# A change to a kernel

A Trainium2 kernel in raw Bass. Each change is traced through the code before it is run; then its result is given, and at the end why.

## The inputs

From the reference program:

~~~python
kernel_name = 'mk_hybrid_d1_jaxref_r8_1a0f43'
~~~

The reference program's inputs, by name, type and shape:

~~~text
L0_attn_a_x: float32 [2, 1024, 256]
L0_attn_a_Wq: float32 [256, 256]
L0_attn_a_Wk: float32 [256, 256]
L0_attn_a_Wv: float32 [256, 256]
L0_attn_a_Wo: float32 [256, 256]
L0_attn_b_attn_norm_w: float32 [256]
L0_attn_b_Wq: float32 [256, 256]
L0_attn_b_Wk: float32 [256, 256]
L0_attn_b_Wv: float32 [256, 256]
L0_attn_b_conv_q: float32 [256, 4]
L0_attn_b_conv_k: float32 [256, 4]
L0_attn_b_conv_v: float32 [256, 4]
L0_attn_b_Wbeta: float32 [32, 256]
L0_attn_b_out_norm_w: float32 [256]
L0_attn_b_Wout: float32 [256, 256]
L0_attn_b_mlp_norm_w: float32 [256]
L0_attn_b_Wgate: float32 [704, 256]
L0_attn_b_Wup: float32 [704, 256]
L0_attn_b_Wdown: float32 [256, 704]
L0_ffn_w_up_q: int32 [1024, 256]
L0_ffn_w_up_scale: float32 [1024, 4]
L0_ffn_b_up: float32 [1024]
L0_ffn_w_up_lora_a: float32 [256, 16]
L0_ffn_w_up_lora_b: float32 [16, 1024]
L0_ffn_w_down_q: int32 [256, 1024]
L0_ffn_w_down_scale: float32 [256, 16]
L0_ffn_b_down: float32 [256]
L0_ffn_w_down_lora_a: float32 [1024, 16]
L0_ffn_w_down_lora_b: float32 [16, 256]
~~~

## The kernel

This version passes the check below. Parts that the changes do not touch are left out, as marked.

~~~python
import concourse.bass as bass
from concourse import mybir
from contextlib import ExitStack
F32 = mybir.dt.float32
BF16 = mybir.dt.bfloat16
I32 = mybir.dt.int32
ACT = mybir.ActivationFunctionType
ALU = mybir.AluOpType
AX = mybir.AxisListType
B, T, D = 2, 1024, 256
H, DK = 32, 8
W = 128
NB = T // W
BT = B * W
KT = D // 128
HH = D // 128
HPH = H // HH
FF = 1024
FT = FF // 128
RANK = 16
QBLK = 64
INTER = 704
IT = (INTER + 127) // 128
TAPS = 4
C = 4
NC_ = W // C
VH = 2
VR = DK // VH
PAIRS_K = [(i, j) for j in range(C - 1) for i in range(j + 1, C)]
KV = DK + VR
PAIRS_Q = [(i, j) for i in range(C) for j in range(i + 1)]
NPK, NPQ = len(PAIRS_K), len(PAIRS_Q)
# ... lines 33 to 35 left out
SROWS = DK * len(PIECE_PAIRS)
MROW = SROWS
PADROW = SROWS + 3
BIG = 1e30
LOG_EXP_SET = "natural_log_exp_and_others"
SILU_SET = "silu_and_others"
LN_EPS, RMS_EPS, L2_MIN2 = 1e-5, 1e-6, 1e-24
HALF = FT // 2
SUB = 32
# ... lines 45 to 57 stand in the diff
    with ExitStack() as ctx:
        def sb(name, shape, dt=F32):
            return ctx.enter_context(nc.sbuf_tensor(name, shape, dt))
        def sem(name):
            return ctx.enter_context(nc.semaphore(name))
# ... lines 63 to 84 left out
        wdown_b = sb("wdown_b", [128, IT, D])
# ... lines 86 to 88 left out
        w_dn = sb("w_dn", [128, FT, D])
# ... lines 90 to 99 left out
        rstd = sb("rstd", [128, B])
# ... lines 101 to 113 left out
        hid_c = sb("hid_c", [128, HALF, BT])
        sqk = sb("sqk", [128, 2, HH * BT])
        conv = sb("conv", [128, 3, HH * BT])
# ... lines 117 to 119 left out
        q_stack = sb("q_stack", [128, RING, HPH, W], BF16)
# ... lines 121 to 125 left out
        m_rows = sb("m_rows", [3 * HPH, 2, W], BF16)
# ... lines 127 to 142 left out
        lane_buf = sb("lane_buf", [128, NC_ * VR * C * (DK + 1)])
# ... lines 144 to 146 left out
        state = sb("state", [128, NC_ + 1, VR, DK, C + 1])
        out_terms = lane_buf[:, 0:VR * W // 2 * (DK + C)].rearrange("p (v c i e) -> p v c i e", v=VR, i=C, e=DK + C)
# ... lines 149 to 151 left out
        gate = probs[:, 0].rearrange("p (i t) -> p i t", i=2)
        bank = [ctx.enter_context(nc.psum_tensor(f"bank{i}", [128, 512], F32)) for i in range(8)]
        score_bank = (bank[3], bank[4])
        late_bank = (bank[4], bank[7])
# ... lines 156 to 193 left out
        pieces_out = sem("pieces_out")
# ... lines 195 to 202 left out
        m_copied = sem("m_copied")
        m_in = [sem(f"m_in{r}") for r in range(RING)]
# ... lines 205 to 255 left out
        act_ready = sem("act_ready")
        mlp_done = sem("mlp_done")
# ... lines 258 to 264 stand in the diff
        inner = [(i, min(128, INTER - 128 * i)) for i in range(IT)]
        N_UNITS = B * H // 2
# ... lines 267 to 295 left out
        block = ctx.enter_context(nc.Block())
        def terms_of(engine, cs, steps=range(C)):
# ... lines 298 to 305 stand in the diff
                    u_l[:, cs].rearrange("p c v j -> p v c j"), ALU.mult)
            return last
        def x2(n):
# ... lines 309 to 318 stand in the diff
            return (n * NG + g) // RING + 1
        @block.sync
        def _(sp):
            def load_x(n):
                if n >= 2:
                    sp.wait_ge(turned, n * 3 - 3)
                sp.dma_start(x_next, x_v[n:n + 1].rearrange("n p b d -> (n p) b d")).then_inc(x_loaded, 16)
            def load_residual(n):
                sp.wait_ge(x_used, n + 1)
                sp.dma_start(x_in[:], x_v[n:n + 1].rearrange("n p b d -> (n p) b d")).then_inc(x_again, 16)
            def load_stacks(n, g):
                b, hh = divmod(g, HH)
                r = slot(n, g)
                sp.dma_start(q_stack[MROW:MROW + 3, r], a["zero_rows"]).then_inc(stacks_in[r], 16)
# ... lines 333 to 344 left out
            def load_pad(n, r):
                sp.dma_start(k_stack[PADROW:PADROW + 1, r],
                             a["pad_row"][:, n * W:(n + 2) * W].rearrange("a (o t) -> a o t", o=1)
                             .broadcast_to([1, HPH, 2 * W])).then_inc(pad_in[r], 16)
            def next_stacks(n, g):
                sp.wait_ge(scores2, (n * NG + g - RING + 1) * UPG)
# ... lines 351 to 353 left out
            def pieces_to_dram(n):
                sp.wait_ge(piece3, n * 2 + 2)
                for p in range(3):
                    sp.dma_start(q_pieces[n, p].rearrange("h b p t -> p (h b) t"),
                                 pieces[:, 0, p, :].rearrange("p (a t) -> p a t", t=W)).then_inc(pieces_out, 16)
# ... lines 359 to 364 stand in the diff
                             o_l.rearrange("p v c i -> p (v c i)")).then_inc(o_out, 16)
            def outputs_in(n):
                sp.wait_ge(o_out, n * 16 + 16)
                for hh in range(HH):
                    sp.dma_start(o_t[:, hh], lane_o[:, hh].rearrange("b p t -> p b t")).then_inc(o_in, 16)
            def to_lanes_dma(n, after_c):
# ... lines 371 to 375 left out
                sp.wait_ge(silu_ready, n * 3 + 3)
                out(2, lane_v)
                sp.wait_ge(unit_ready, n * 2 + 1)
                out(0, lane_q)
                sp.wait_ge(unit_ready, n * 2 + 2)
                out(1, lane_k)
                sp.wait_ge(lanes_out, n * 96 + 96)
                if after_c:
                    sp.wait_ge(wout_done, n)
                def into(src, dst):
                    sp.dma_start(dst[:].rearrange("p k t -> p (k t)"),
                                 src.rearrange("b hh (h o d) t -> (b hh h) o (d t)", o=1, d=DK)
                                 .broadcast_to([B * H, VH, DK * W])).then_inc(lanes_in, 16)
                into(lane_k, k_l)
                sp.dma_start(v_l.rearrange("p k t -> p (k t)"),
                             lane_v.rearrange("b hh (h v) t -> (b hh h) (v t)", v=VR)).then_inc(lanes_in, 16)
                into(lane_q, q_l)
            def body(t, scan=True, tail=True, following=True, front=True):
# ... lines 394 to 396 left out
                if front:
# ... lines 398 to 410 stand in the diff
                    to_lanes_dma(n, scan)
                if tail:
                    sp.wait_ge(out_ready, t)
                    sp.dma_start(out_v[t - 1:t].rearrange("n p b d -> (n p) b d"), x2(t - 1)
                                 ).then_inc(out_stored, 16)
            for dst, src in early:
                sp.dma_start(dst, src).then_inc(early_in, 16)
            load_x(0)
            for dst, src in consts:
                sp.dma_start(dst, src).then_inc(consts_in, 16)
            sp.wait_ge(zeroed, 1)
            for p in range(3):
                sp.dma_start(k_pieces[0, p, :, :, :, 0].rearrange("h b p t -> p (h b) t"),
                             q_stack[:, 0, 0:HH * B, :]).then_inc(pad_out, 16)
            for dst, src in plain:
                sp.dma_start(dst, src).then_inc(weights_in, 16)
            for i, m in inner:
                sp.dma_start(wdown_b[0:m, i, :], a["wdown_b"][128 * i:128 * i + m, :]).then_inc(weights_in, 16)
            load_residual(0)
            pieces_to_dram(0)
            sp.wait_ge(pieces_out, 144)
            sp.wait_ge(pad_out, 48)
            sp.wait_ge(stack_init, 2)
            for g in range(RING):
                load_stacks(0, g)
# ... lines 436 to 441 stand in the diff
                body(t)
            body(NB - 2, front=False)
            body(NB - 1, following=False, front=False)
            body(NB, scan=False, following=False, front=False)
            sp.wait_ge(out_stored, 16 * NB)
        @block.gpsimd
        def _(pool):
            pool.memset(q_stack[:], 0.0).then_inc(zeroed, 1)
# ... lines 450 to 455 left out
            pool.memset(state[:, NC_], 0.0).then_inc(zeroed, 1)
# ... lines 457 to 472 left out
            def residual(n):
                pool.wait_ge(y_ready, n + 1)
                pool.tensor_tensor(x2(n), x2(n), z(n), ALU.add).then_inc(xy_ready, 1)
# ... lines 476 to 480 left out
            def pair_rows(n):
                pool.wait_ge(pairs_copied, n + 1)
                at = NPK
                for i in range(C):
                    last = pool.tensor_copy(mm_[:, i, 0:i + 1, :], pair_l[:, at:at + i + 1, :])
                    at += i + 1
# ... lines 487 to 507 stand in the diff
            for t in range(1, NB - 1):
                body(t)
            body(NB - 1, following=False)
            body(NB, scan=False, following=False)
        @block.scalar
        def _(act):
            nc.scalar.preload_act_table_set(LOG_EXP_SET)
            act.dma_start(qk_staged, a["wqkv_a"][:, 0:2 * D].rearrange("(k p) n -> p k n", p=128)).then_inc(early_in, 16)
# ... lines 516 to 539 left out
            def norm_next(n):
                act.wait_ge(vars_next, n + 1)
                rsqrt(rstd[:], mv[:, :, 1], lnv[:], 0, 1.0).then_inc(rstd_next, 1)
# ... lines 543 to 551 left out
            def turn_c(n, k):
                act.wait_ge(turned_c, n * 2 + k)
                act.copy(feat_c[:].rearrange("p k b t -> p (k b t)"), bank[7][:]).then_inc(feat_c_ready, 1)
# ... lines 555 to 566 left out
            def values_out(n):
                act.wait_ge(qkv_done, n * 3 + 3)
                for b in range(B):
                    last = act.copy(v_ext[:, b, 1, :, 0:DK],
                                    bank[6][:, b * D:(b + 1) * D].rearrange("p (h d) -> p h d", d=DK))
                last.then_inc(v_done, 1)
# ... lines 573 to 584 stand in the diff
                               scale=float(DK) ** -0.5).then_inc(exp_done, 1)
            def out_rows(n, g):
                act.wait_ge(pv_done, n * NG + g + 1)
# ... lines 588 to 601 stand in the diff
                        if u == NEXT_AT["queries"]:
                            piece_first(n + 1, 0, after_p)
                        if u == NEXT_AT["keys"]:
                            piece_first(n + 1, 1, after_p)
                        for s in range(2):
                            if u == NEXT_AT["second"] + s:
                                piece_second(n + 1, s)
                            if u == NEXT_AT["third"] + s:
# ... lines 610 to 622 stand in the diff
                act.wait_ge(hid_done, n * FT + i + 1)
                act.activation(hid[:, i, :], bank[1 + i % 2][:, 0:BT], ACT.Relu,
                               bias=b_up[:, i:i + 1]).then_inc(hid_ready, 1)
            def norms_z(n):
# ... lines 627 to 630 left out
                rsqrt(rstd[:], lnv[:], lnt[:], 1, 1.0 / D).then_inc(sq_rstd, 1)
# ... lines 632 to 644 left out
            def silu_twice(n, s):
                act.wait_ge(conv_ready, n * 3 + s + 1)
                done(act.activation(conv[:, s], conv[:, s], ACT.Silu))
                act.activation(conv[:, s], conv[:, s], ACT.Silu).then_inc(silu_ready, 1)
                if s < 2:
                    act.wait_ge(silu_ready, n * 3 + s + 1)
                    act.activation(sqk[:, s], conv[:, s], ACT.Square).then_inc(sq_ready, 1)
            def l2_norms(n):
                for s in range(2):
                    act.wait_ge(ss_done, n * 2 + s + 1)
                    done(act.activation(sqk[:, s], bank[1 + s][:], ACT.Relu, bias=eps[:, 2:3]))
                    done(act.activation(sqk[:, s], sqk[:, s], ACT.Ln, bias=eps[:, 3:4]))
                    act.activation(sqk[:, s], sqk[:, s], ACT.Exp, scale=-0.5).then_inc(rn_ready, 1)
            def pairs_out(n):
                act.wait_ge(pairs_done, n + 1)
                act.copy(pair_l.rearrange("p a c -> p (a c)"), bank[6][:]).then_inc(pairs_copied, 1)
            def output_squares(n):
                act.wait_ge(o_in, n * 32 + 32)
                act.activation(o_n, o_t, ACT.Square).then_inc(osq_ready, 1)
            def output_rstd(n):
                act.wait_ge(oss_done, n + 1)
                rsqrt(rs_o[:], bank[6][:, 0:BT], rs_o[:], 1, 1.0 / D).then_inc(ors_ready, 1)
            def y_stats(n):
                act.wait_ge(y_ready, n + 1)
                for b in range(B):
                    done(act.activation(sq[:], z(n)[:, b], ACT.Square, accum_out=lnv_y[:, b:b + 1]))
                rsqrt(rstd_y[:], lnv_y[:], lnt_y[:], 1, 1.0 / D).then_inc(rstd_y_ready, 1)
            def y_scale(n):
                act.wait_ge(rstd_y_ready, n + 1)
                act.wait_ge(o_turned, min(n + 3, NB) * NG)
                for b in range(B):
                    last = act.activation(tok_c[:, b], z(n)[:, b], ACT.Copy, scale=rstd_y[:, b:b + 1])
                last.then_inc(tok_c_ready, 1)
            def gate_of(n, i):
                m = inner[i][1]
                act.wait_ge(gu_done, n * IT + i + 1)
                if i >= 2:
                    act.wait_ge(act_ready, n * IT + i - 1)
                act.activation(gate[0:m, i % 2], late_bank[i % 2][0:m, 0:BT], ACT.Silu).then_inc(gate_ready, 1)
            def norm_c(n):
                act.wait_ge(var_c_ready, n + 1)
# ... lines 686 to 709 stand in the diff
                    gate_of(s, 2)
# ... lines 711 to 720 left out
                if following:
                    norms_z(n)
                    turn_a(n, 3)
# ... lines 724 to 731 stand in the diff
                    raw_of(n, 2)
                    if scan:
# ... lines 734 to 762 stand in the diff
            for k in range(KT):
                last = act.copy(wqkv_a[:, k, 0:2 * D].rearrange("p (a d h) -> p a d h", d=DK, h=HPH),
                                qk_staged[:, k].rearrange("p (a h d) -> p a d h", d=DK, h=HPH))
# ... lines 766 to 775 left out
            values_out(0)
# ... lines 777 to 782 stand in the diff
            for t in range(1, NB - 2):
                body(t)
            body(NB - 2, front=False)
            body(NB - 1, following=False, front=False)
            body(NB, scan=False, following=False, front=False)
        MAX_AT = {}
# ... lines 789 to 797 stand in the diff
            def mark(ins):
# ... lines 799 to 824 left out
            def norm_next_vars(n):
                dve.wait_ge(x_loaded, n * 16 + 16)
                variance(x_next, stats, mv, vars_next)
            def norm_next_apply(n):
                subtract_scale(x_next, tok_next, mv, rstd, rstd_next, n + 1).then_inc(tok_next_ready, 1)
# ... lines 830 to 835 left out
            def max_piece(n, g, step, before):
# ... lines 837 to 848 left out
            def max_pieces(n, g):
                before = None
                for step in range(4):
                    before = max_piece(n, g, step, before)
# ... lines 853 to 912 left out
            def products(n, hh):
# ... lines 914 to 917 left out
                at = 0
# ... lines 919 to 929 left out
            def til_first(n):
                dve.wait_ge(lanes_in, n * 48 + 48)
                dve.wait_ge(beta_ready, n + 1)
                for src, width, lo in ((k_l, DK, 0), (v_l, VR, DK)):
                    last = dve.scalar_tensor_tensor(
                        out=til[:, :, :, lo:lo + width].rearrange("p c i k -> p k (c i)"), in0=src[:], scalar=-1.0,
                        in1=beta_l[:].rearrange("p (o t) -> p o t", o=1).broadcast_to([128, width, W]),
                        op0=ALU.mult, op1=ALU.mult)
                mark(last)
            def pair_scale(n):
                dve.wait_ge(pairs_copied, n + 1)
                bc = beta_l[:].rearrange("p (c i) -> p i c", i=C)
                at = 0
                for j in range(C - 1):
                    m = C - 1 - j
                    last = dve.scalar_tensor_tensor(out=pair_l[:, at:at + m, :], in0=pair_l[:, at:at + m, :], scalar=-1.0,
                                                    in1=bc[:, j + 1:C], op0=ALU.mult, op1=ALU.mult)
                    at += m
                mark(last)
                done(dve.tensor_copy(state[:, 0, :, :, C], state[:, NC_, :, :, C]))
            def til_column(n, j):
                m = C - 1 - j
                at = PAIRS_K.index((j + 1, j))
                g = pair_l[:, at:at + m, :].rearrange("p i (c o) -> p c i o", o=1).broadcast_to([128, NC_, m, KV])
                done(dve.tensor_tensor(tmp_til[:, :, 0:m], g, til[:, :, j:j + 1].broadcast_to([128, NC_, m, KV]), ALU.mult))
                last = dve.tensor_tensor(til[:, :, j + 1:C], til[:, :, j + 1:C], tmp_til[:, :, 0:m], ALU.add)
                if j == C - 2:
                    mark(last)
                    dve.wait_ge(vstep, steps)
                    dve.nop().then_inc(tm_ready, 1)
                else:
                    done(last)
# ... lines 962 to 968 stand in the diff
                        max_unit(n + dn, u)
                if at in OUT_AT:
                    out_scale(n, OUT_AT[at])
                return before
            def scan(n, lo, hi, following, front):
# ... lines 974 to 978 left out
                for c in range(lo, hi):
                    at = mark(dve.tensor_tensor(
# ... lines 981 to 986 left out
                    at = mark(dve.tensor_reduce(u_l[:, c], first[:, c], AX.X, ALU.add))
# ... lines 988 to 990 left out
                    at = mark(dve.tensor_tensor(
# ... lines 992 to 997 left out
                    at = mark(dve.tensor_reduce(state[:, c + 1, :, :, C], state[:, c], AX.X, ALU.add))
# ... lines 999 to 1004 left out
            def reduce_terms(half):
                cs = slice(half * NC_ // 2, (half + 1) * NC_ // 2)
# ... lines 1007 to 1011 left out
            def second_terms(i, before):
                if i == 0:
                    dve.wait_ge(vstep, before)
                return mark(terms_of(dve, slice(NC_ // 2, NC_), range(i, i + 1)))
            def second_sums(before):
                dve.wait_ge(vstep, before)
                reduce_terms(1).then_inc(o_ready, 1)
            def output_norm(n):
                dve.wait_ge(ors_ready, n + 1)
                dve.wait_ge(oss_done, n + 1)
                for hh in range(HH):
                    last = dve.scalar_tensor_tensor(out=o_n[:, hh].rearrange("p b t -> p (b t)"),
                                                    in0=o_t[:, hh].rearrange("p b t -> p (b t)"), scalar=-1.0,
                                                    in1=rs_o[:], op0=ALU.mult, op1=ALU.mult)
                last.then_inc(on_ready, 1)
            def y_of(n):
                dve.wait_ge(wout_done, n + 1)
                dve.tensor_tensor(flat2(z(n)), bank[6][:], flat2(z(n)), ALU.add).then_inc(y_ready, 1)
# ... lines 1030 to 1038 stand in the diff
                dve.wait_ge(xy_ready, n + 1)
                done(dve.tensor_tensor(flat2(x2(n)), bank[5][:], flat2(x2(n)), ALU.add))
                variance(x2(n), stats_c, mv_c, var_c_ready)
            def third_apply(n):
                subtract_scale(x2(n), tok_c, mv_c, rstd_c, rstd_c_ready, n + 1).then_inc(tok_c_ready, 1)
            def result(n):
                dve.wait_ge(ffn_c_done, n + 1)
                dve.wait_ge(x3b_ready, n + 1)
                dve.tensor_tensor(flat2(x2(n)), bank[5][:], flat2(x2(n)), ALU.add).then_inc(out_ready, 1)
            def body(t, has_scan=True, tail=True, following=True, front=True):
# ... lines 1049 to 1064 stand in the diff
                    other = None
# ... lines 1066 to 1072 stand in the diff
                    out_scale(n, 3)
                    dve.wait_ge(o_scaled, n * 4 + 4)
# ... lines 1075 to 1093 left out
                if has_scan:
                    step = first_sums(t)
                if tail:
                    act_of(s, 2)
                for i in range(C):
                    if has_scan:
                        step = second_terms(i, step)
# ... lines 1101 to 1110 left out
                    z_of(n)
                if front:
# ... lines 1113 to 1139 stand in the diff
            dve.nop().then_inc(x_used, 1)
            dve.wait_ge(early_in, 16 * (len(early) + 2))
            norm_next_vars(0)
            dve.tensor_scalar(nidentb[:], ident[:], -1.0, None, ALU.mult).then_inc(nident_ready, 1)
            norm_next_apply(0)
# ... lines 1145 to 1147 left out
            dve.tensor_scalar(q_stack[:], q_stack[:], stack_cols[:, 0:1], None, ALU.add).then_inc(stack_init, 1)
# ... lines 1149 to 1168 left out
            dve.wait_ge(weights_in, 16 * (len(plain) + IT))
            for k in range(KT):
                for w, i in ((wqkv_b[:, k], 0), (wbeta[:, k], 0), (wout_b[:, k], 1), (wgu[:, k], 2)):
                    last = dve.tensor_scalar(w, w, norm_w[:, i, k:k + 1], None, ALU.mult)
            last.then_inc(weights_scaled, 1)
            for g in range(DONE_EARLY):
# ... lines 1175 to 1180 stand in the diff
            for t in range(1, NB - 2):
                body(t)
            body(NB - 2, front=False)
# ... lines 1184 to 1186 left out
        def _(pe):
            f = feat[:].rearrange("p k b t -> p k (b t)")
            fc = feat_c[:].rearrange("p k b t -> p k (b t)")
            def turn(src, dst_bank):
                for k in range(KT):
                    for b in range(B):
                        at = (k * B + b) * W
                        last = pe.transpose(dst_bank[:, at:at + W], src[:, b, k * 128:(k + 1) * 128], ident[:])
                return last
            def turn_a(n, k):
                pe.wait_ge(tok_ready, n * 3 + k)
                turn(tok, bank[0]).then_inc(turned, 1)
                pe.wait_ge(feat_ready, n * 3 + k)
            def turn_next(n):
                pe.wait_ge(tok_next_ready, n + 1)
                turn(tok_next, bank[7]).then_inc(turned_next, 1)
            def turn_c(n, k):
                pe.wait_ge(tok_c_ready, n * 2 + k)
                turn(tok_c, bank[7]).then_inc(turned_c, 1)
            def to_tokens(dst, src, w, tiles):
                for b in range(B):
                    for k, m in tiles:
# ... lines 1209 to 1220 stand in the diff
                    pe.wait_ge(feat_next, n + 1)
                    if n >= 2:
                        pe.wait_ge(pairs_copied, n - 1)
                for hh in range(HH):
                    for k in range(KT):
                        last = pe.matmul(bank[6 + s][:, hh * BT:(hh + 1) * BT],
                                         wqkv_a[:, k, s * D + hh * 128:s * D + (hh + 1) * 128],
                                         fc[:, k], start=(hh == 0 and k == 0), stop=(k == KT - 1),
                                         skip_group_check=True)
                last.then_inc(qkv_done, 1)
            def leave_out(n, s, j, piece, rest):
                pe.wait_ge(piece, n * 2 + s + 1)
                pe.matmul(bank[6 + s][:], nidentb[:], pieces[:, s, j], start=False, stop=True,
                          skip_group_check=True).then_inc(rest, 1)
# ... lines 1235 to 1266 left out
            def turn_max(n, g):
                pe.wait_ge(mpieces_ready, n * NG + g + 1)
                if n or g:
                    pe.wait_ge(m_copied, n * NG + g)
                if g == DONE_EARLY and n + 1 < NB:
                    pe.wait_ge(piece3, n * 2 + 4)
                pe.transpose(max_bank[0:3 * HPH, 0:W], mpieces[:, g].rearrange("p j h -> p (j h)"),
                             identb[:]).then_inc(m_turned, 1)
            def scores(n, u):
                g, v = divmod(u, UPG)
                r = slot(n, g)
# ... lines 1278 to 1284 stand in the diff
                pe.matmul(pb[:], identb[:], tri_mask[:].rearrange("p (o t) -> p o t", o=1)
                          .broadcast_to([128, 2, 2 * W]), start=True, stop=False, skip_group_check=True)
                for hp in range(2):
                    for kb in range(2):
                        at = (hp * 2 + kb) * W
                        last = pe.matmul(pb[:, at:at + W], k_stack[:, r, 2 * v + hp, kb * W:(kb + 1) * W],
                                         q_stack[:, r, 2 * v + hp, :], start=False, stop=True,
                                         skip_group_check=True)
                last.then_inc(scores2, 1)
            def values(n, u):
                g, v = divmod(u, UPG)
                pe.wait_ge(exp_done, n * N_UNITS + u + 1)
                if v == 0 and g:
                    pe.wait_ge(o_copied, n * NG + g)
# ... lines 1299 to 1307 left out
            def turn_out(n, g):
                pe.wait_ge(o_copied, n * NG + g + 1)
                if g:
                    pe.wait_ge(o_scaled, n * NG + g)
# ... lines 1312 to 1314 left out
            def attention(n, after_p, front):
                pe.wait_ge(v_done, n + 1)
                for u in range(N_UNITS + 1):
                    dn, *vs = PASS1.get(u, (2,))
                    if dn == 0 or dn == 1 and front:
                        for v in vs:
# ... lines 1321 to 1328 stand in the diff
                        if u == NEXT_AT["queries"]:
                            queries_keys(n + 1, 0)
                        if u == NEXT_AT["keys"]:
                            queries_keys(n + 1, 1)
                        for s in range(2):
                            if u == NEXT_AT["second"] - 1 + s:
                                leave_out(n + 1, s, 0, piece1, rest1)
                            if u == NEXT_AT["third"] - 1 + s:
# ... lines 1337 to 1342 stand in the diff
                        values(n, u - 1)
# ... lines 1344 to 1353 left out
                turn(tok, bank[0]).then_inc(turned, 1)
# ... lines 1355 to 1361 stand in the diff
                    pe.wait_ge(max_done, (n + 1) * N_UNITS + 2 * UPG)
# ... lines 1363 to 1366 left out
            def ffn_up(n, i):
                if i >= 2:
                    pe.wait_ge(hid_ready, n * FT + i - 1)
                for k in range(KT):
                    last = pe.matmul(bank[1 + i % 2][:, 0:BT], w_up[:, k, i * 128:(i + 1) * 128],
                                     f[:, k], start=(k == 0), stop=(k == KT - 1))
                last.then_inc(hid_done, 1)
# ... lines 1374 to 1380 stand in the diff
                    for k in range(KT):
                        last = pe.matmul(bank[4][b * H * VH:(b + 1) * H * VH, 0:W], wbeta[:, k, :], feat[:, k, b, :],
                                         start=(k == 0), stop=(k == KT - 1))
                last.then_inc(projb_done, 1)
# ... lines 1385 to 1394 left out
            def square_sums(n):
                for s in range(2):
                    pe.wait_ge(raw_ready, n * 3 + s + 1)
                    pe.wait_ge(sq_ready, n * 2 + s + 1)
                    pe.matmul(bank[1 + s][:], head_sum[:], sqk[:, s], start=True, stop=True).then_inc(ss_done, 1)
            def pairs(n):
                if n:
                    pe.wait_ge(y_ready, n)
                for hh in range(HH):
                    pe.wait_ge(prod_ready, n * HH + hh + 1)
                    for b in range(B):
                        g = b * HH + hh
                        last = pe.matmul(bank[6][:], to_lanes[:, g], prodk[:, hh, b].rearrange("p a c -> p (a c)"),
                                         start=(hh == 0 and b == 0), stop=(hh == HH - 1 and b == B - 1))
                last.then_inc(pairs_done, 1)
# ... lines 1410 to 1417 left out
            def output_product(n):
                pe.wait_ge(on_ready, n + 1)
                pe.wait_ge(ors_ready, n + 1)
                to_tokens(bank[6], o_n.rearrange("p k b t -> p k (b t)"), wout_b,
                          [(k, 128) for k in range(KT)]).then_inc(wout_done, 1)
            def gate_up(n, i):
# ... lines 1424 to 1426 left out
                if i >= 2:
                    pe.wait_ge(act_ready, n * IT + i - 1)
                for g in range(2):
                    for k in range(KT):
                        last = pe.matmul(late_bank[i % 2][0:m, g * BT:(g + 1) * BT],
                                         wgu[:, k, g * INTER + 128 * i:g * INTER + 128 * i + m],
                                         fc[:, k], start=(k == 0), stop=(k == KT - 1))
# ... lines 1434 to 1440 stand in the diff
                        pe.wait_ge(feat_c_ready, n * 2 + 2)
                        if following:
                            pe.wait_ge(beta_exp, n + 3)
                    if i >= 2:
                        pe.wait_ge(hid_c_ready, n * FT + i - 1)
                    for k in range(KT):
# ... lines 1447 to 1463 stand in the diff
                    for i in range(3):
# ... lines 1465 to 1475 left out
                    ffn_down(n)
# ... lines 1477 to 1505 stand in the diff
            pe.wait_ge(early_in, 16 * (len(early) + 2))
# ... lines 1507 to 1603 left out
~~~

## The check

Each version is built for the chip and then run in the instruction-level simulator with its race detector on. The run must end, and the outputs must be finite and agree with the reference within bounds. A version can fail by a data race, a semaphore race, a deadlock, NaN or inf, wrong values, a read of memory that it has not written, or a refusal by the build. The simulator fills memory that was never written with NaN and refuses most reads of bytes that still belong to an earlier tile.

## Change 1, to the kernel above

~~~diff
--- before.py
+++ after.py
@@ -45,13 +45,13 @@
 SPAN = W + SUB
 VE = DK + 1
 RING = 3
-BEGIN = 8
-PASS1 = {14: (0, 0, 1), 15: (0, 2, 3), 16: (0, 4, 5), 17: (0, 6, 7)}
-PASS1.update({25 + v: (1, v) for v in range(8)})
+BEGIN = 5
+PASS1 = {13: (0, 0, 1), 14: (0, 2, 3), 15: (0, 4, 5), 16: (0, 6, 7)}
+PASS1.update({20 + v: (1, v) for v in range(8)})
 DONE_EARLY = 3
-NEXT_AT = {"rstd": 3, "turn": 6, "queries": 8, "keys": 9, "second": 11, "third": 13}
-PAIRS_AT = 4
-TURN_AT = 20
+NEXT_AT = {"turn": 1, "queries": 3, "keys": 4, "second": 6, "third": 8}
+TURN_AT = 19
+TURN_NEXT_AT = 30
 UPG = HPH // 2
 NG = B * HH
 def layer_program(nc, a):
@@ -258,7 +258,6 @@
         x3b_ready = sem("x3b_ready")
         hid_c_done = sem("hid_c_done")
         hid_c_ready = sem("hid_c_ready")
-        ffn_c_half = sem("ffn_c_half")
         ffn_c_done = sem("ffn_c_done")
         out_ready = sem("out_ready")
         out_stored = sem("out_stored")
@@ -298,8 +297,13 @@
             qc = q_l[:].rearrange("p k (c i) -> p i c k", i=C)
             n_c = cs.stop - cs.start
             for i in steps:
-                for v in range(VR):
-                    engine.tensor_tensor(out_terms[:, v, :, i, 0:DK], state[:, cs, v, :, C], qc[:, i, cs, :], ALU.mult)
+                if engine is nc.vector:
+                    engine.tensor_tensor(out_terms[:, :, :, i, 0:DK],
+                                         state[:, cs, :, :, C].rearrange("p c v k -> p v c k"),
+                                         qc[:, i:i + 1, cs, :].broadcast_to([128, VR, n_c, DK]), ALU.mult)
+                else:
+                    for v in range(VR):
+                        engine.tensor_tensor(out_terms[:, v, :, i, 0:DK], state[:, cs, v, :, C], qc[:, i, cs, :], ALU.mult)
                 last = engine.tensor_tensor(
                     out_terms[:, :, :, i, DK:DK + C],
                     mm_[:, i, :, cs].rearrange("p j (o c) -> p o c j", o=1).broadcast_to([128, VR, n_c, C]),
@@ -309,10 +313,13 @@
             return x2_ring[:, n % 3]
         def z(n):
             return z_ring[:, n % 2]
-        def inner_tile(m, i):
+        def late_tile(n, m, i):
             if i < HALF:
                 return hid_c[0:m, i]
-            return conv[0:m, 2, (i - HALF) * BT:(i - HALF + 1) * BT]
+            at = (i - HALF) * BT
+            if n < NB - 2:
+                return lane_buf[0:m, VR * W // 2 * (DK + C) + at:VR * W // 2 * (DK + C) + at + BT]
+            return conv[0:m, 1:3].rearrange("p s t -> p (s t)")[:, at:at + BT]
         def slot(n, g):
             return (n * NG + g) % RING
         def turns(n, g):
@@ -359,6 +366,10 @@
                     for late in range(2):
                         sp.dma_start(k_pieces[n + late, p, :, :, :, 1 - late].rearrange("h b p t -> p (h b) t"),
                                      pieces[:, 1, p, :].rearrange("p (a t) -> p a t", t=W)).then_inc(pieces_out, 16)
+            def load_max(n, g):
+                sp.wait_ge(m_copied, n * NG + g + 1)
+                sp.dma_start(q_stack[MROW:MROW + 3, slot(n, g)],
+                             m_rows[:, g % 2, :].rearrange("(j h) t -> j h t", j=3)).then_inc(m_in[slot(n, g)], 16)
             def outputs_out(n):
                 sp.wait_ge(o_ready, n + 1)
                 sp.dma_start(lane_o.rearrange("b hh (h v) t -> (b hh h) (v t)", v=VR),
@@ -398,13 +409,19 @@
                     pieces_to_dram(n + 1)
                     sp.wait_ge(pieces_out, n * 144 + 288)
                     next_stacks(n + 1, 0)
+                if following:
+                    load_max(n, 3)
+                if front:
                     next_stacks(n + 1, 1)
+                    load_max(n + 1, 0)
                     next_stacks(n + 1, 2)
+                    load_max(n + 1, 1)
                 if scan:
                     outputs_out(t)
                     outputs_in(t)
                 if front:
                     load_residual(n + 1)
+                    load_max(n + 1, 2)
                 if n + 2 < NB:
                     load_x(n + 2)
                 if following:
@@ -436,6 +453,8 @@
                 load_pad(0, g)
             sp.wait_ge(tok_next_ready, 1)
             load_x(1)
+            for g in range(DONE_EARLY):
+                load_max(0, g)
             body(-1, scan=False, tail=False)
             body(0, tail=False)
             for t in range(1, NB - 2):
@@ -487,21 +506,26 @@
                 last.then_inc(pairs_kept, 1)
             def values_til(n):
                 pool.wait_ge(tm_ready, n + 1)
+                if n >= 2:
+                    pool.wait_ge(ffn_c_done, n - 1)
                 pool.tensor_copy(first[:, :, :, :, DK], til[:, :, :, DK:KV].rearrange("p c i v -> p c v i")
                                  ).then_inc(til_ready, 1)
             def body(t, scan=True, tail=True, following=True):
                 nonlocal steps
                 steps = 0
                 if scan:
-                    pair_rows(t)
-                    values_til(t)
                     first_terms(t)
                 if following:
                     ffn_bias(t + 1)
+                if scan and following:
+                    residual(t)
                 if tail:
                     ffn_bias_c(t - 1)
-                if scan:
+                if scan and not following:
                     residual(t)
+                if following:
+                    pair_rows(t + 1)
+                    values_til(t + 1)
                 pool.sem_clear(gstep)
             body(-1, scan=False, tail=False)
             body(0, tail=False)
@@ -573,12 +597,8 @@
             def max_rows(n, g):
                 act.wait_ge(m_turned, n * NG + g + 1)
                 if n * NG + g >= 2:
-                    act.wait_ge(m_in[slot(n, g - 2)], turns(n, g - 2) * 48)
+                    act.wait_ge(m_in[slot(n, g - 2)], turns(n, g - 2) * 16)
                 act.copy(m_rows[:, g % 2], max_bank[0:3 * HPH, 0:W]).then_inc(m_copied, 1)
-                act.wait_ge(m_copied, n * NG + g + 1)
-                for j in range(3):
-                    act.dma_start(q_stack[MROW + j:MROW + j + 1, slot(n, g)], m_rows[j * HPH:(j + 1) * HPH, g % 2, :]
-                                  ).then_inc(m_in[slot(n, g)], 16)
             def exp_of(n, u):
                 act.wait_ge(scores2, n * N_UNITS + u + 1)
                 act.activation(probs[:, u % 2], score_bank[u % 2][:], ACT.Exp,
@@ -588,14 +608,9 @@
                 if g:
                     act.wait_ge(o_turned, n * NG + g)
                 act.copy(o_rows, bank[5][:]).then_inc(o_copied, 1)
-            def attention(n, after_p, front):
+            def attention(n, after_p, tail, front):
                 for u in range(N_UNITS):
                     exp_of(n, u)
-                    if front:
-                        if u == NEXT_AT["rstd"]:
-                            norm_next(n + 1)
-                    if u == PAIRS_AT and after_p:
-                        pairs_out(n - 1)
                     if front:
                         if u == NEXT_AT["turn"]:
                             turn_next(n + 1)
@@ -610,13 +625,16 @@
                                 piece_third(n + 1, s)
                     if u == TURN_AT:
                         max_rows(n, 3)
+                    if u == TURN_NEXT_AT and front:
+                        max_rows(n + 1, 0)
                     if u and u % UPG == 0:
                         out_rows(n, u // UPG - 1)
                 out_rows(n, NG - 1)
                 done(act.copy(v_ext[:, :, 0, :, 0:DK], v_ext[:, :, 1, :, 0:DK]))
+                if tail:
+                    y_scale(n - 2)
                 turn_a(n, 1)
                 if front:
-                    max_rows(n + 1, 0)
                     values_out(n + 1)
                     max_rows(n + 1, 1)
             def relu_a(n, i):
@@ -686,24 +704,21 @@
                 rsqrt(rstd_c[:], mv_c[:, :, 1], lnv_c[:], 0, 1.0).then_inc(rstd_c_ready, 1)
             def relu_c(n, i):
                 act.wait_ge(hid_c_done, n * FT + i + 1)
-                if i == HALF:
-                    act.wait_ge(ffn_c_half, n + 1)
-                act.activation(hid_c[:, i % HALF, :], late_bank[i % 2][:, 0:BT], ACT.Relu,
+                act.activation(late_tile(n, 128, i), late_bank[i % 2][:, 0:BT], ACT.Relu,
                                bias=b_up[:, i:i + 1]).then_inc(hid_c_ready, 1)
             def body(t, scan=True, tail=True, following=True, front=True):
                 nonlocal steps
                 steps = 0
                 n, s = t + 1, t - 1
                 if following:
-                    attention(n, scan, front)
-                elif scan:
-                    pairs_out(t)
-                if tail:
-                    y_scale(s)
+                    attention(n, scan, tail, front)
+                if tail:
+                    if not following:
+                        y_scale(s)
+                    turn_c(s, 1)
                 if following:
                     norm_a(n, 1)
                 if tail:
-                    turn_c(s, 1)
                     nc.scalar.preload_act_table_set(SILU_SET)
                     gate_of(s, 0)
                     gate_of(s, 1)
@@ -724,8 +739,6 @@
                     beta_exp_of(n)
                     raw_of(n, 0)
                     raw_of(n, 1)
-                if tail:
-                    norm_c(s)
                 if front:
                     max_rows(n + 1, 2)
                 if following:
@@ -734,29 +747,26 @@
                         output_squares(t)
                         output_rstd(t)
                     nc.scalar.preload_act_table_set(SILU_SET)
+                    for i in range(3):
+                        silu_twice(n, i)
+                    nc.scalar.preload_act_table_set(LOG_EXP_SET)
+                if tail:
+                    norm_c(s)
+                if following:
+                    l2_norms(n)
+                    if scan:
+                        y_stats(t)
                 if tail:
                     turn_c(s, 2)
-                if following:
-                    silu_twice(n, 0)
-                if tail:
-                    relu_c(s, 0)
-                    relu_c(s, 1)
-                if following:
-                    silu_twice(n, 1)
-                if tail:
-                    relu_c(s, 2)
-                    relu_c(s, 3)
-                if following:
-                    silu_twice(n, 2)
-                    nc.scalar.preload_act_table_set(LOG_EXP_SET)
-                    l2_norms(n)
-                if tail:
-                    for i in range(HALF, FT):
+                    for i in range(FT):
                         relu_c(s, i)
-                if scan:
-                    if not following:
-                        output_squares(t)
-                        output_rstd(t)
+                if n + 2 < NB:
+                    norm_next(n + 2)
+                if following:
+                    pairs_out(n)
+                if scan and not following:
+                    output_squares(t)
+                    output_rstd(t)
                     y_stats(t)
                 act.sem_clear(astep)
             act.wait_ge(early_in, 16 * (len(early) + 2))
@@ -777,6 +787,7 @@
             act.wait_ge(weights_in, 16 * (len(plain) + IT))
             for g in range(DONE_EARLY):
                 max_rows(0, g)
+            norm_next(1)
             act.sem_clear(astep)
             body(-1, scan=False, tail=False)
             body(0, tail=False)
@@ -789,9 +800,10 @@
         for step, (dn, *vs) in PASS1.items():
             for at, v in enumerate(vs):
                 MAX_AT[4 * (step - BEGIN) + 1 + 2 * at] = (dn, v + (0 if dn else DONE_EARLY * UPG))
-        PIECES_AT = {4 * (18 - BEGIN) + k: (0, 3, k) for k in range(4)}
+        PIECES_AT = {4 * (17 - BEGIN) + k: (0, 3, k) for k in range(4)}
+        PIECES_AT.update({4 * (28 - BEGIN) + k: (1, 0, k) for k in range(4)})
         OUT_AT = {4 * (step - BEGIN) + 2: g for g, step in enumerate((11, 19, 27))}
-        CUTS = N_UNITS + 1 - BEGIN, 28, 29, NC_
+        CUTS = N_UNITS + 1 - BEGIN, 30, 31, NC_
         @block.vector
         def _(dve):
             steps = 0
@@ -962,7 +974,8 @@
             def between(n, at, before, front):
                 if at in PIECES_AT:
                     dn, g, step = PIECES_AT[at]
-                    before = max_piece(n + dn, g, step, before)
+                    if front or not dn:
+                        before = max_piece(n + dn, g, step, before)
                 if at in MAX_AT:
                     dn, u = MAX_AT[at]
                     if front or not dn:
@@ -1030,9 +1043,7 @@
             def act_of(n, i):
                 m = inner[i][1]
                 dve.wait_ge(gate_ready, n * IT + i + 1)
-                if i == HALF and n + 3 < NB:
-                    dve.wait_ge(pieces_out, n * 144 + 576)
-                dve.tensor_tensor(inner_tile(m, i), late_bank[i % 2][0:m, BT:2 * BT], gate[0:m, i % 2],
+                dve.tensor_tensor(late_tile(n, m, i), late_bank[i % 2][0:m, BT:2 * BT], gate[0:m, i % 2],
                                   ALU.mult).then_inc(act_ready, 1)
             def third_residual(n):
                 dve.wait_ge(mlp_done, n + 1)
@@ -1049,16 +1060,6 @@
                 nonlocal steps
                 steps = 0
                 n, s = t + 1, t - 1
-                if front:
-                    norm_next_vars(n + 1)
-                if has_scan:
-                    til_first(t)
-                if front:
-                    norm_next_apply(n + 1)
-                if has_scan:
-                    pair_scale(t)
-                    for j in range(C - 1):
-                        til_column(t, j)
                 if has_scan:
                     scan(t, 0, CUTS[0], following, front)
                 else:
@@ -1066,7 +1067,6 @@
                     for at in range(4 * CUTS[0] if following else 0):
                         other = between(n, at, other, front)
                 if front:
-                    max_pieces(n + 1, 0)
                     for u in range(UPG, UPG + 4):
                         max_unit(n + 1, u)
                 if following:
@@ -1113,27 +1113,36 @@
                     for u in range(2 * UPG + 2, 3 * UPG):
                         max_unit(n + 1, u)
                     max_pieces(n + 1, 2)
-                if tail:
-                    third_residual(s)
                 if following:
                     beta_of(n)
                     convolve(n, 0, front)
-                if tail:
-                    third_apply(s)
-                if following:
                     convolve(n, 1, front)
                     if has_scan:
                         output_norm(t)
                     convolve(n, 2, front)
                     keep_taps()
+                if tail:
+                    third_residual(s)
                 if has_scan:
                     if not following:
                         output_norm(t)
                     y_of(t)
+                if tail:
+                    third_apply(s)
                 if following:
                     units(n)
                     products(n, 0)
                     products(n, 1)
+                if n + 2 < NB:
+                    norm_next_vars(n + 2)
+                if following:
+                    til_first(n)
+                if n + 2 < NB:
+                    norm_next_apply(n + 2)
+                if following:
+                    pair_scale(n)
+                    for j in range(C - 1):
+                        til_column(n, j)
                 if tail:
                     result(s)
                 dve.sem_clear(vstep)
@@ -1175,6 +1184,8 @@
                 for u in range(g * UPG, (g + 1) * UPG):
                     max_unit(0, u)
                 max_pieces(0, g)
+            norm_next_vars(1)
+            norm_next_apply(1)
             dve.sem_clear(vstep)
             body(-1, has_scan=False, tail=False)
             body(0, tail=False)
@@ -1209,12 +1220,11 @@
                         last = pe.matmul(dst[:, b * D:(b + 1) * D], src[0:m, k, b * W:(b + 1) * W],
                                          w[0:m, k, :], start=(k == 0), stop=(k == tiles[-1][0]))
                 return last
-            def to_tokens_c(w, tile, tiles, final):
+            def to_tokens_c(n, w, tiles):
                 for b in range(B):
                     for k, m in tiles:
-                        last = pe.matmul(bank[5][:, b * D:(b + 1) * D], tile(m, k)[:, b * W:(b + 1) * W],
-                                         w[0:m, k, :], start=(b == 0 and k == 0), stop=(k == final),
-                                         skip_group_check=True)
+                        last = pe.matmul(bank[5][:, b * D:(b + 1) * D], late_tile(n, m, k)[:, b * W:(b + 1) * W],
+                                         w[0:m, k, :], start=(k == 0), stop=(k == tiles[-1][0]))
                 return last
             def queries_keys(n, s):
                 if s == 0:
@@ -1278,7 +1288,7 @@
                 if u == 0 and n:
                     pe.wait_ge(raw_ready, n * 3)
                 if v == 0:
-                    pe.wait_ge(m_in[r], turns(n, g) * 48)
+                    pe.wait_ge(m_in[r], turns(n, g) * 16)
                 if u >= 2 or n:
                     pe.wait_ge(exp_done, n * N_UNITS + u - 1)
                 pb = score_bank[u % 2]
@@ -1321,8 +1331,6 @@
                             scores_max(n + dn, v + (0 if dn else DONE_EARLY * UPG))
                     if u < N_UNITS:
                         scores(n, u)
-                    if u == PAIRS_AT and after_p:
-                        pairs(n - 1)
                     if front:
                         if u == NEXT_AT["turn"]:
                             turn_next(n + 1)
@@ -1337,6 +1345,8 @@
                                 leave_out(n + 1, s, 1, piece2, rest2)
                     if u == TURN_AT:
                         turn_max(n, 3)
+                    if u == TURN_NEXT_AT and front:
+                        turn_max(n + 1, 0)
                     if u == 1 and n >= 3:
                         pe.wait_ge(out_ready, n - 2)
                     if u:
@@ -1355,7 +1365,6 @@
                 if front:
                     for v in range(UPG + 6, 2 * UPG):
                         scores_max(n + 1, v)
-                    turn_max(n + 1, 0)
                     values_in(n + 1, 0)
                 pe.wait_ge(feat_ready, n * 3 + 1)
                 if front:
@@ -1374,7 +1383,9 @@
             def ffn_down(n):
                 pe.wait_ge(hid_ready, n * FT + FT)
                 to_tokens(bank[3], hid, w_dn, [(k, 128) for k in range(FT)]).then_inc(ffn_done, 1)
-            def beta_in(n, front):
+            def beta_in(n, tail, front):
+                if tail:
+                    pe.wait_ge(act_ready, (n - 1) * IT)
                 if front:
                     pe.wait_ge(max_done, (n + 1) * N_UNITS + DONE_EARLY * UPG)
                 for b in range(B):
@@ -1434,7 +1445,7 @@
                 last.then_inc(gu_done, 1)
             def mlp_down(n):
                 pe.wait_ge(act_ready, n * IT + IT)
-                to_tokens_c(wdown_b, inner_tile, inner, IT - 1).then_inc(mlp_done, 1)
+                to_tokens_c(n, wdown_b, inner).then_inc(mlp_done, 1)
             def ffn_c_up(n, lo, hi, following):
                 for i in range(lo, hi):
                     if i == 0:
@@ -1447,17 +1458,13 @@
                         last = pe.matmul(late_bank[i % 2][:, 0:BT], w_up[:, k, i * 128:(i + 1) * 128],
                                          fc[:, k], start=(k == 0), stop=(k == KT - 1))
                     last.then_inc(hid_c_done, 1)
-            def ffn_c_down(n, half):
-                pe.wait_ge(hid_c_ready, n * FT + (half + 1) * HALF)
-                to_tokens_c(w_dn, lambda m, k: hid_c[0:m, k % HALF],
-                            [(k, 128) for k in range(half * HALF, (half + 1) * HALF)], FT - 1
-                            ).then_inc((ffn_c_half, ffn_c_done)[half], 1)
+            def ffn_c_down(n):
+                pe.wait_ge(hid_c_ready, n * FT + FT)
+                to_tokens_c(n, w_dn, [(k, 128) for k in range(FT)]).then_inc(ffn_c_done, 1)
             def body(t, scan=True, tail=True, following=True, front=True):
                 n, s = t + 1, t - 1
                 if following:
                     attention(n, scan, front)
-                elif scan:
-                    pairs(t)
                 if tail:
                     pe.wait_ge(m_copied, min(n * NG + NG + 2 if front else n * NG + NG, NB * NG))
                     turn_c(s, 1)
@@ -1477,29 +1484,27 @@
                 if front:
                     for v in range(2 * UPG, DONE_EARLY * UPG):
                         scores_max(n + 1, v)
-                if tail:
-                    mlp_down(s)
                 if following:
                     turn_a(n, 3)
-                    beta_in(n, front)
+                    beta_in(n, tail, front)
                     delta_in(n, front)
                     if scan:
                         output_sums(t, front)
                 if tail:
+                    mlp_down(s)
+                if following:
+                    if scan:
+                        output_product(t)
+                    square_sums(n)
+                if tail:
                     if front:
                         pe.wait_ge(m_copied, (n + 1) * NG + DONE_EARLY)
                     turn_c(s, 2)
-                    ffn_c_up(s, 0, HALF, following)
-                if following and scan:
-                    output_product(t)
-                if tail:
-                    ffn_c_up(s, HALF, HALF + 2, following)
-                if following:
-                    square_sums(n)
-                if tail:
-                    ffn_c_down(s, 0)
-                    ffn_c_up(s, HALF + 2, FT, following)
-                    ffn_c_down(s, 1)
+                    ffn_c_up(s, 0, FT, following)
+                if following:
+                    pairs(n)
+                if tail:
+                    ffn_c_down(s)
                 if scan and not following:
                     output_sums(t, front)
                     output_product(t)
~~~

### Trace

1. Diff in order:
   - Constants: `BEGIN` 8→5, `PASS1`, `NEXT_AT`, `TURN_AT` 19, `TURN_NEXT_AT` 30. `ffn_c_half` is dropped.
   - `terms_of`: one wide product on the vector engine.
   - `late_tile` replaces `inner_tile`: `hid_c`, `lane_buf` tail or `conv[1:3]`.
   - SP: `load_max`, one DMA per group; `m_in` counts 16 instead of 48.
   - Pool: `pair_rows` and `values_til` move to the previous body's end, with a `ffn_c_done` wait.
   - ACT: `norm_next`, `pairs_out`, `y_scale`, `y_stats`, `norm_c`, `relu_c` and `max_rows(n+1,0)` move.
   - DVE: til work and the next norm move to the body's end; `CUTS` and `PIECES_AT` change; a `pieces_out` wait goes.
   - PE: `pairs`, `mlp_down`, `ffn_c_*`, `turn_max` move; bank 5 gets plain groups; `beta_in` gains a wait.

2. Attention steps. `N_UNITS` = 32 and `UPG` = 8. `MAX_AT` for steps 13..16 gives 33..47, and `PIECES_AT` for step 17 starts at 48. Steps 20..27 give 61..89, and the new pieces sit at 92..95. `CUTS[0]` = 28, so positions run to 111. Each piece follows its eight units. `turn_max(n,3)` at 19 and `turn_max(n+1,0)` at 30 follow. Queries, keys, second and third keep their offsets (8,9,11,13 to 3,4,6,8), so PE `leave_out` at 5..8 still meets ACT pieces at 3..9 in order.

3. Does `turn_next` at u=1 overwrite bank 7 or `feat_c` in use? The last late bank-7 user is `ffn_c_up` with i=7. `ffn_c_down` waits `hid_c_ready, n * FT + FT`, so ACT has read bank 7. The `feat_c` write on ACT follows `relu_c`, which waited `hid_c_done`. Closed.

4. Bank 6 around the moved `pairs`. Body t runs `pairs(t+1)`, whose copy makes `pairs_copied` t+2. The next body calls `queries_keys(t+3,0)`, which waits `pairs_copied, n - 1` = t+2. For m=2 in body 0 the wait is 1, given by body -1. Against `output_product(t)`: `pairs(t+1)` waits `y_ready, n` = t+1. For `pairs(0)`, `values_out(1)` reads bank 6 earlier on the ACT queue than the silu and `l2_norms` instructions on which `prod_ready` rests. ACT is strict FIFO by the Trainium skill's PSUM page. Closed.

5. The new `lane_buf` tiles. It holds 32·4·4·9 = 4608 elements per partition. `out_terms` takes 4·64·12 = 3072. The late tiles reach 3072 + 4·256 = 4096, inside it. `first` covers 144 per chunk, so chunks 21..28 overlap. Can `values_til(n)` overwrite a tile in use? It runs in body t=n-1, whose late block is n-2. It waits `ffn_c_done, n - 1`, exactly that block's increment. `act_of(s,2)` follows `first_sums`, hence the scan; inner tiles 4 and 5 come later on the same engine. `relu_c` with i≥4 follows `mlp_down` through `mlp_done`, `third_apply` and `turn_c`. Other aliases in lines 144 to 151 are left out.

6. For n=6 and 7, `conv[:,1:3]` holds 1024 elements and at+BT reaches 1024. Body 7 writes it after body 6's `til_first(7)` waited `lanes_in` 384; SP put those DMAs after `lanes_out`. The removed `pieces_out` wait guarded `conv[:,2]`; only blocks with no further pieces use it now as a late tile.

7. Bank 4 and bank 5. `beta_in` waits `act_ready, (n - 1) * IT`, the last of block s=n-2, before overwriting bank 4. `ffn_c_up` waits `beta_exp, n + 3`. In bank 5 each b finishes all k before the next b starts; the later start clears bits, not data, as the Trainium skill's PSUM page states. `mlp_down` and `ffn_c_down` are separated by `third_residual`; the next attention waits `out_ready, n - 2`.

8. Deadlock in a middle body. DVE: `output_norm`, `convolve(n,2)`, `third_residual`, `y_of`, `third_apply`, units, products, `norm_next_vars`, til. PE runs `mlp_down`, `output_product`, `square_sums`, `turn_c(s,2)`, `ffn_c_up`, `pairs`. `mlp_down` needs only `act_ready`. `output_product` needs `output_norm`, which precedes `third_residual`. ACT's silus precede `norm_c`, which needs `third_residual`; `y_stats` needs `y_of`, before `third_apply`. `norm_next` needs `norm_next_vars`; `pairs_out` needs the products. Pool's `residual(t)` needs `y_of(t)` only. No cycle appears.

9. SP. `load_max(n,3)` stands after `next_stacks(n + 1, 0)`, which needs scores2 of (4n+2)·8, reached at u=15. The copy comes at u=19 and is needed at u=24. `load_max(n+1,0)` needs u=30; `max_rows(n+1,1)` needs the load of (n,3), already issued. At start the first three loads follow `load_x(1)`, which DVE's `norm_next_vars(1)` needs. One DMA adds 16 and every reader uses ·16. Closed.

10. Is the `load_max` source legal? `m_rows[:, g % 2, :].rearrange("(j h) t -> j h t", j=3)` gives steps of 16 rows, 1 row, 1 element, so the second dim steps partitions. The Trainium skill's DMA page says such an SBUF pattern builds and runs, yet the DGE takes the partition from dim 0 only. On the chip h=1..15 would come from later bytes of partitions 0, 16 and 32. The SBUF page calls flat indexing of the access pattern the reading that does move partitions. The check here is the simulator; no printed line settles which reading it takes. Under the flat reading all 48 rows land at `[3, 16, 128]`, equal to the three old DMAs.

11. The wide vector product. Output `[128,4,16,8]`, state permuted to p v c k, and `qc` broadcast over v: three free dims each, all SBUF. `pair_scale(0)` now runs in body -1 and reads `state[:, NC_]`, memset by Pool early; its `zeroed` waiter on DVE lies in left-out lines. At the end of a body with `following`, `til_column` waits `vstep` before the clear, so no increment stays open there.

12. Weighing. The semaphore arithmetic of every move matches exactly, and no cycle or bank overlap was found. The riskiest data access for overlap is the `lane_buf` tail, closed by `pool.wait_ge(ffn_c_done, n - 1)`. The remaining doubt is the partition-splitting source of `load_max`: wrong values or foreign bytes if modelled as on the chip, harmless under flat indexing. The forecast is a pass, with that reservation.

Verdict before the run: it passes the check (chance of passing: 60 in 100).

### Result

The version was refused by the build.

~~~text
AssertionError: Cannot rearrange SBTensorHandle or PSumTensorHandle across different partitions
  line 1606, in kernel: layer_program(nc, aps)
  line 327, in layer_program: @block.sync
  line 457, in _: load_max(0, g)
  line 372, in load_max: m_rows[:, g % 2, :].rearrange("(j h) t -> j h t", j=3)).then_inc(m_in[slot(n, g)], 16)
~~~

## Trying a fix

Step 10 doubted this source: `(j h) t -> j h t` splits the 48 partitions of `m_rows` into 3 and 16, which the build refuses from `load_max(0, g)`. The repair needs one partition slice per `j`, hence three completions, and 48 per turn in both `m_in` waits.

~~~diff
--- before.py
+++ after.py
@@ -369,6 +369,7 @@
             def load_max(n, g):
                 sp.wait_ge(m_copied, n * NG + g + 1)
-                sp.dma_start(q_stack[MROW:MROW + 3, slot(n, g)],
-                             m_rows[:, g % 2, :].rearrange("(j h) t -> j h t", j=3)).then_inc(m_in[slot(n, g)], 16)
+                for j in range(3):
+                    sp.dma_start(q_stack[MROW + j:MROW + j + 1, slot(n, g)],
+                                 m_rows[j * HPH:(j + 1) * HPH, g % 2, :]).then_inc(m_in[slot(n, g)], 16)
             def outputs_out(n):
                 sp.wait_ge(o_ready, n + 1)
@@ -598,5 +599,5 @@
                 act.wait_ge(m_turned, n * NG + g + 1)
                 if n * NG + g >= 2:
-                    act.wait_ge(m_in[slot(n, g - 2)], turns(n, g - 2) * 16)
+                    act.wait_ge(m_in[slot(n, g - 2)], turns(n, g - 2) * 48)
                 act.copy(m_rows[:, g % 2], max_bank[0:3 * HPH, 0:W]).then_inc(m_copied, 1)
             def exp_of(n, u):
@@ -1289,5 +1290,5 @@
                     pe.wait_ge(raw_ready, n * 3)
                 if v == 0:
-                    pe.wait_ge(m_in[r], turns(n, g) * 16)
+                    pe.wait_ge(m_in[r], turns(n, g) * 48)
                 if u >= 2 or n:
                     pe.wait_ge(exp_done, n * N_UNITS + u - 1)
~~~

The three transfers use the access forms of the kernel before the change, but remain on SP behind `m_copied`. Each writes one row of `q_stack`, and both printed readers count all three completions, so neither a partial row set nor early reuse of `m_rows` is allowed. The remaining risk is a fault that the refusal hid: the reordered bodies, the new `lane_buf` aliases or the semaphore waits in left-out lines. The printed waits make a pass more likely than not. Chance of passing: 69 in 100.

The patched version deadlocked.

~~~text
DeadlockException: Deadlock detected!
simulate(): machine quiescent with 56 timeline(s) still parked — deadlock:
  core 0 I-1101: parked on SemWait { wait: SyncWait { sync_type: semaphore, id: 200, ant_name: Some("tok_c_ready"), wait_mode: sem_ge_imm, wait_value: Some(14), wait_reg: None }, receive_overhead_ns: 35 }
  core 0 I-1102: parked on DeviceAcquire { device: Engine { engine: Pool, component: WAIT_STAGE }, role: OTHER, parts: DeviceParts { mask: 65535, mode: 0 } }
  core 0 I-1104: parked on DeviceAcquire { device: Engine { engine: Pool, component: WAIT_STAGE }, role: OTHER, parts: DeviceParts { mask: 65535, mode: 0 } }
  core 0 I-1105: parked on DeviceAcquire { device: Engine { engine: Pool, component: WAIT_STAGE }, role: OTHER, parts: DeviceParts { mask: 65535, mode: 0 } }
[cut]
~~~

### A second try, on top of the first

The refusal is gone, and a deadlock that it hid now shows. The cut message has Pool parked on `tok_c_ready` 14, likely `ffn_bias_c(6)` in body 7. Two calls per block, `y_scale` and `third_apply`, make 14 the completion of `third_apply(6)`. The change put that behind `output_norm(7)` and `y_of(7)` on DVE. Body 7 has `following=False`: PE runs `output_sums(7)` and `output_product(7)` after `turn_c(6, 2)`, which waits for 14, and ACT runs `output_rstd(7)` after its own `turn_c(6, 2)`. So `output_norm(7)` never gets `ors_ready` 8. Step 8 traced only a middle body. Without a following block, `third_apply` must precede `output_norm`, as before the change. Mending DVE leaves the PE and ACT orders and every middle body as they are.

~~~diff
--- before.py
+++ after.py
@@ -1125,9 +1125,11 @@
                 if tail:
                     third_residual(s)
+                    if not following:
+                        third_apply(s)
                 if has_scan:
                     if not following:
                         output_norm(t)
                     y_of(t)
-                if tail:
+                if tail and following:
                     third_apply(s)
                 if following:
~~~

In body 7, `third_apply(6)` now needs only `norm_c(6)`, which follows `third_residual(6)`. It frees both `turn_c(6, 2)` calls, then the late products, `output_sums(7)`, `output_norm(7)`, `output_product(7)` and `y_of(7)`. Body 8 has no scan, so its order holds. Counts stay unchanged. The risk is an overlap of the last blocks' tiles in `conv[:, 1:3]` with `o_t` or `o_n`, whose places are left out, or a race that the simulator had not yet reported. Chance of passing: 77 in 100.

The patched version passed the check.

The run confirms both repairs together for the check; the patched version was not run on a chip. The patch cures both faults without removing a wait, but gives up the single transfer per group. "The repair needs one partition slice per `j`" is too strong: the unsplit slice `m_rows[:, g % 2, :]` would also avoid the refused rearrange. That `ffn_bias_c(6)` was the parked wait is a guess at left-out lines.

## Why change 1 failed

An on-chip operand takes its partitions from dim 0 alone, as the Trainium skill's SBUF and DMA pages state; the builder enforces this on a rearrange. The old loop was protected by slicing along dim 0 for each `j`. For the second fault, no engine may wait, ahead of its own increment, for work that another engine reaches only after that increment. The old DVE order, `third_apply(s)` before `output_norm(t)`, kept this.

On a chip. The build refuses this version, so no program exists and nothing reaches a chip.

The trace in hindsight. Step 10 reached the right expression, saw that "the second dim steps partitions", and then asked only how the chip and the simulator would read it. It assumed that the pattern could be built at all. The printed SBUF rearranges of the passing kernel keep the partition dim whole as the first dim; a split that regroups rows, such as `"(k p) n -> p k n"` on `a["wqkv_a"]`, acts on a kernel input in DRAM. That contrast pointed to a refusal.

Step 8 holds for the middle body that it names, but it was the only body traced for a deadlock. The last body with a scan was not followed, and the first try's run showed the deadlock there once the refusal was gone. Step 12's "no cycle" stretched the middle body's finding to every move, and is false for that body.

To carry over. When several DMAs over partition slices are merged into one, check that no rearrange of the on-chip operand splits its partition dim. When work is reordered under flags such as `following`, trace a body for each combination of flags that the kernel calls, the first and last ones included.
